# A change to a kernel

A Trainium2 kernel in raw Bass. Each change is traced through the code before it is run; then its result is given, and at the end why.

## The inputs

From the reference program:

~~~python
kernel_name = 'mk_metaformer_d1_conv_nchw1024_r4_c70659'
~~~

The reference program's inputs, by name, type and shape:

~~~text
x: float32 [8, 256, 32, 32]
L0_conv_in_proj_w: float32 [768, 256]
L0_conv_in_proj_b: float32 [768]
L0_conv_dw_w: float32 [256, 1, 3]
L0_conv_dw_b: float32 [256]
L0_conv_dbc_w: float32 [34, 256]
L0_conv_dbc_b: float32 [34]
L0_conv_A_log: float32 [2, 8]
L0_conv_Dparam: float32 [2]
L0_conv_mobius: float32 [2, 4]
L0_conv_out_proj_w: float32 [256, 256]
L0_conv_out_proj_b: float32 [256]
L0_ffn_gate_w: float32 [256, 8]
L0_ffn_gate_b: float32 [8]
L0_ffn_expert_w: float32 [8, 256, 256]
L0_ffn_expert_b: float32 [8, 256]
~~~

## The kernel

This version passes the check below. Parts that the changes do not touch are left out, as marked.

~~~python
import math
from contextlib import ExitStack
import concourse.bass as bass
from concourse import mybir
F32 = mybir.dt.float32
F32R = mybir.dt.float32r
I32 = mybir.dt.int32
U32 = mybir.dt.uint32
ALU = mybir.AluOpType
ACT = mybir.ActivationFunctionType
AX = mybir.AxisListType
P = 128
PART = 32
# ... lines 14 to 18 left out
        self.sem, self.per, self.start = sem, per, start
    def at(self, unit, k):
        return unit * self.per + k + self.start
class Chunk:
    def __init__(self, q):
        self.q, self.two, self.four = q, q % 2, q % 4
        self.turn2, self.turn4 = q // 2, q // 4
        self.row = (q + 2) % 4
class Steps:
    def __init__(self, engine, counts, unit):
        self.engine, self.counts, self.unit, self.k = engine, counts, unit, 0
    def did(self, instruction):
        instruction.then_inc(self.counts.sem, 1)
        self.k += 1
    def settle(self):
        self.engine.wait_ge(self.counts.sem, self.counts.at(self.unit, self.k))
    def end(self):
        assert self.k == self.counts.per, (self.k, self.counts.per)
def metaformer(nc, x, in_w, in_b, dw_w, dw_b, dbc_w, dbc_b, a_log, d_par, mobius, out_w, out_b,
               gate_w, gate_b, exp_w, exp_b, out):
    NB, C, H, W = x.shape
    N = H * W
    HEADS, S = a_log.shape
    E = gate_w.shape[1]
    KC = C // P
    NT = N // P
    MI = in_w.shape[0] // P
    GB = 4
    NG = NB // GB
    ST = HEADS * GB
    R = 1 + 2 * S
    RW = P + R
    HALF = N // 2
# ... lines 52 to 55 left out
    rows_d = [nc.dram_tensor(f"rows_scratch{g}", (P, NT * HEADS, GB, RW), F32).ap() for g in range(NG)]
# ... lines 57 to 61 left out
    with ExitStack() as ctx:
        def sb(name, shape, dt=F32):
            return ctx.enter_context(nc.sbuf_tensor(name, shape, dt))
# ... lines 65 to 68 left out
        def signal(name, per, start=1):
            counted.append(Signal(sem(name), per, start))
            return counted[-1]
# ... lines 72 to 93 left out
        same = sb("same", [P, P])
        before = sb("before", [P, P])
# ... lines 96 to 100 left out
        own_rows = sb("own_rows", [P, ST])
# ... lines 102 to 118 left out
        ssm = sb("ssm", [P, KC, N + 2])
        xf = sb("xf", [P, KC, N])
# ... lines 121 to 124 left out
        std = sb("std", [P, NT])
        rstd = sb("rstd", [P, NT])
        root = sb("root", [P, NT])
        euler = sb("euler", [P, HEADS * NT])
        minus = sb("minus", [P, HEADS * NT])
        dbx = sb("dbx", [P, HEADS * NT, 1 + S])
        sp = sb("sp", [P, 6, HEADS * NT])
        xr = [sb(f"xr{i}", [P, ST, RW])[:, :, :] for i in range(2)]
        xr += [v.rearrange("p a n -> p (a n)")[:, 0:ST * RW].rearrange("p (t c) -> p t c", c=RW)
               for v in (xin[:, :, :], xtm[:, :, :])]
        bct = sb("bct", [P, 2, S, ST])
        cs = sb("cs", [P, 2, ST])
        args = sb("args", [P, 2, ST, HEADS * S])
        dtri = sb("dtri", [P, ST, SUB])
        dists = sb("dists", [P, 2, ST, SUB])
        dist = [dists[:, i, :, :] for i in range(2)]
        ee = rg[:, :, :].rearrange("p a n -> p (a n)").rearrange("p (s n) -> p s n", s=S)
        dskip = sb("dskip", [P, SUB])
# ... lines 143 to 149 stand in the diff
        cr1 = sb("cr1", [P, S, ST * SUB], F32R)
        xb = [xhl[:, :, :, :], cr1[:, :, :].rearrange("p (v k q) n -> p v k (q n)", v=2, k=KC)]
        cr = [xhl[:, :, :, :].rearrange("p v k n -> p (v k n)").rearrange("p (s n) -> p s n", s=S), cr1[:, :, :]]
        kbd = sb("kbd", [P, ST, P])
        sm = sb("sm", [P, ST, P])
        hs = [sb(f"hs{i}", [P, P]) for i in range(4)]
        ysb = [sb(f"ysb{i}", [P, ST, P]) for i in range(2)]
        soft = [sb(f"soft{i}", [P, 3, TPH, E]) for i in range(2)]
        softs = sb("softs", [P, 3, TPH])
        wide = [sm[:, 4 * i:4 * i + 3, :].rearrange("p a b -> p (a b)").rearrange("p (t j e) -> p t j e", j=3, e=PART)
                for i in range(2)]
        wt = sb("wt", [3 * PART, HALF], F32R)
        expb3 = sb("expb3", [3 * PART, C], F32R)
        lgt = dists[0:E, 0, :, :].rearrange("e t n -> e (t n)")
        bank = [ctx.enter_context(nc.psum_tensor(f"bank{i}", [P, 512], F32)) for i in range(8)]
        argx = bank[0][:, SUB:SUB + 2 * P].rearrange("p (i t x) -> p i t x", i=2, t=ST)
        win_raw = ssm[:, :, :].rearrange("p k n -> p (k n)")[:, 0:MI * C].rearrange("p (m c) -> p m c", c=C)
        wout_raw = ssm[:, :, :].rearrange("p k n -> p (k n)")[:, MI * C:(MI + KC) * C].rearrange("p (m c) -> p m c", c=C)
        wexp_raw = [kbd[:, :, :].rearrange("p t n -> p (t n)"), dists[:, :, :, :].rearrange("p i t n -> p (i t n)")]
        staged = [[v.rearrange("p a c -> p (a c)").rearrange("p (t c) -> p t c", c=HEADS * RW) for v in xr[0:2]],
# ... lines 170 to 174 left out
        ties = cwt[0][:, :]
        cx = [cwt[i][:, 2 * j * NT:2 * (j + 1) * NT].rearrange("p (h t) -> p h t", t=NT)
              for i in (1, 2) for j in range(8)]
        names = ysb[0][:, 0:2, :].rearrange("p a n -> p (a n)").bitcast(U32).rearrange("p (j w) -> p j w", w=16)
        z = ssm[:, :, 0:HALF]
        tcm = ssm[:, :, HALF:2 * HALF]
        ttm = [v.rearrange("p (t c) -> p t c", c=C)
               for v in (xf[:, 0, :], ysb[0][:, :, :].rearrange("p s n -> p (s n)"))]
        xn3 = xf[:, 1, :].rearrange("p (t c) -> p t c", c=C)
# ... lines 184 to 186 left out
        x3h, x3l = ((v[:, :, HALF:2 * HALF],
                     rlf[:, i * KC * HALF:(i + 1) * KC * HALF].rearrange("p (k n) -> p k n", k=KC))
                    for i, v in enumerate((xhl[:, 0], xhl[:, 1])))
        rg0 = stage[:, :, :].rearrange("p t c -> p (t c)")[:, 0:2 * KC * HALF].rearrange("p (k n) -> p k n", n=HALF)
        y0 = ssm[:, :, HALF:2 * HALF].rearrange("p k (t c) -> p k t c", c=C)
# ... lines 192 to 222 left out
        conv_ready = signal("conv_ready", KC)
        xf_ready = signal("xf_ready", KC)
        dbc_full = signal("dbc_full", 1)
        dbc_used = signal("dbc_used", 3)
        neg_ready = signal("neg_ready", 2)
        rows_full = signal("rows_full", 4)
        rows_staged = signal("rows_staged", 4)
        rows_ready = signal("rows_ready", 4)
        soft_front = signal("soft_front", 5)
        rows_stored = [signal(f"rows_stored{i}", 32) for i in range(2)]
        res_stored = signal("res_stored", 16)
        gate_stored = signal("gate_stored", 16)
        dve1 = signal("dve1", 2 * NT)
        dve1_conv = signal("dve1_conv", KC)
        soft_steps = signal("soft_steps", 14)
        xr_ready = [signal(f"xr_ready{i}", 16 * HEADS, start=0) for i in range(4)]
        bt_ready = signal("bt_ready", 1)
        dtri_ready = signal("dtri_ready", 1)
# ... lines 241 to 247 stand in the diff
        exp_args = signal("exp_args", 1)
        w_ready = signal("w_ready", 4)
        rows_hi = signal("rows_hi", 4)
        r6_steps = signal("r6_steps", 3)
        bc_stored = signal("bc_stored", 16)
        bc_loaded = signal("bc_loaded", 16 * (1 + ST))
        dist_set = signal("dist_set", 1)
        e_ready = signal("e_ready", S)
        bc_full = [signal(f"bc_full{i}", (S + 2 - i) // 3) for i in range(3)]
        bc_used = [signal(f"bc_used{i}", (S + 1 - i) // 3) for i in range(3)]
        last_product = signal("last_product", 1)
        summed = signal("summed", S - 1)
        k_ready = signal("k_ready", 2)
# ... lines 261 to 267 stand in the diff
        cr_zero = [sem(f"cr_zero{i}") for i in range(2)]
        h_zero = sem("h_zero")
        kbd_zero = sem("kbd_zero")
        rg0_ready = sem("rg0_ready")
        rg3_ready = signal("rg3_ready", 16)
        x3_ready = signal("x3_ready", 16)
        gathered = [signal(f"gathered{i}", 16 * HEADS * TPH, start=0) for i in range(2)]
        idx3_ready = signal("idx3_ready", 1)
        idx3_step = signal("idx3_step", 3)
        res_full = [signal(f"res_full{i}", 1) for i in range(2)]
        res_free = [signal(f"res_free{i}", 1) for i in range(2)]
        y_full = [signal(f"y_full{i}", 1) for i in range(2)]
        wt_full = signal("wt_full", 1)
        wt_high = signal("wt_high", 1)
        wt_ready = signal("wt_ready", 1)
        bias_full = [signal(f"bias_full{i}", 1) for i in range(2)]
        bias_added = [signal(f"bias_added{i}", 1) for i in range(2)]
        t_full = [signal(f"t_full{i}", 1) for i in range(2)]
        t_copied = [signal(f"t_copied{i}", 1) for i in range(2)]
# ... lines 287 to 310 left out
        S_BANK, BC_BANK, A_BANK, B_BANK, SY_BANK = 0, 1, 4, 5, 6
        X_BANKS, XN_BANKS, D_BANK, R_BANKS = (0, 1, 4, 5), (4, 5, 0, 1), 7, (6, 4, 5, 6)
        WEXP_PARTS = 4
        FRONT_BANKS = (5, 4)
        def row_bank(b, f):
            return R_BANKS[f] if b + 1 < NB else (6, 6, 7, 6)[f]
        def chunks(body):
            for q in range(CHUNKS):
                body(q)
        def bc(ap, axis, n):
            shape = list(ap.shape)
            shape.insert(axis, n)
            return ap.unsqueeze(axis).broadcast_to(shape)
        def rows_of_all_stored(engine, b):
            for i in range(2):
                engine.wait_ge(rows_stored[i].sem, rows_stored[i].at((b + 1 - i) // 2, 0))
        def part_waits(engine):
            engine.sem_inc(parted, 1)
        def token_rows(dst, i):
# ... lines 330 to 335 stand in the diff
        def _(sync):
            def load_x(b):
                sync.dma_start(xin[:, :, :], x_v[b]).then_inc(xin_ready.sem, 16)
            def transposed(b):
                for i in range(2):
                    sync.wait_ge(x_full[i].sem, x_full[i].at(b, 2))
            sync.dma_start(mob[:, :, :].rearrange("p h q -> p (h q)"),
                           mobius.rearrange("h q -> (h q)").partition_broadcast(P)).then_inc(mob_in, 16)
            load_x(0)
            sync.dma_start(win_raw, in_w.rearrange("(m p) c -> p m c", p=P)).then_inc(win_in, 16)
            sync.dma_start(wout_raw, out_w.rearrange("(m p) c -> p m c", p=P)).then_inc(win_in, 16)
            sync.dma_start(dbcraw[:, :], dbc_w).then_inc(win_in, 16)
            for dst, src in (
                (inb[:, :], in_b.rearrange("(m p) -> p m", p=P)),
                (dww[:, :, :], dw_w.rearrange("(k p) o t -> p k (o t)", p=P)),
                (dwb[:, :], dw_b.rearrange("(k p) -> p k", p=P)),
                (dbcb[:, :, :].rearrange("p h r -> p (h r)"), dbc_b.partition_broadcast(P)),
                (acol[:, :, :].rearrange("p h s -> p (h s)"), a_log.rearrange("h s -> (h s)").partition_broadcast(P)),
# ... lines 354 to 358 left out
            ):
                sync.dma_start(dst, src).then_inc(small_in, 16)
# ... lines 361 to 367 left out
            def store_rows(b):
                sync.wait_ge(rows_ready.sem, rows_ready.at(b, 4))
                sync.wait_ge(rows_staged.sem, rows_staged.at(b, 4))
                for hf, v in enumerate(staged[b % 2]):
                    sync.dma_start(rows_d[b // GB][:, hf * TPH * HEADS:(hf + 1) * TPH * HEADS, b % GB, :],
                                   v.rearrange("p t (h c) -> p (t h) c", h=HEADS)).then_inc(rows_stored[b % 2].sem, 16)
            def spread(c):
                sync.wait_ge(a_free.sem, a_free.at(c.q, 1))
                sync.wait_ge(bc_loaded.sem, bc_loaded.at(c.q, 0))
                sync.dma_start(bc_d[c.two], r6[:, :, :].bitcast(F32)).then_inc(bc_stored.sem, 16)
# ... lines 378 to 381 left out
                src = bc_d[c.two].rearrange("(s t) r c -> t r s c", t=ST)
                for t in range(ST):
                    sync.dma_start(cr[c.two][6 * t:6 * t + 6, :, t * SUB:(t + 1) * SUB].bitcast(F32),
                                   src[t, :, :, P:P + SUB]).then_inc(bc_loaded.sem, 16)
                sync.dma_start(bl[c.two][0:6 * ST, :, :].bitcast(F32), bc_d[c.two].rearrange("(s t) r c -> t r s c", t=ST)[
# ... lines 387 to 421 left out
            def store_y(c):
                for h in range(HEADS):
                    sync.wait_ge(y2_used[h].sem, y2_used[h].at(c.q, 1))
                sync.dma_start(y_d[c.q // NT][c.q % NT], ysb[c.two][:, :, :]).then_inc(
                    y_stored[c.two].sem, 16)
            def body(q):
# ... lines 428 to 435 left out
                if q == CHUNKS - 2:
                    for h in range(HEADS):
                        sync.wait_ge(y2_full[h].sem, y2_full[h].at(q - 2, 1))
# ... lines 439 to 465 left out
        def _(pool):
# ... lines 467 to 502 left out
            pool.memset(ssm[:, :, 0:1], 0.0).then_inc(pads_done, 1)
            pool.memset(ssm[:, :, N + 1:N + 2], 0.0).then_inc(pads_done, 1)
# ... lines 505 to 539 left out
            def steps_and_rows(b):
                half = TPH * HEADS
                for hf, v in enumerate(staged[b % 2]):
# ... lines 543 to 545 left out
                for hf, v in enumerate(staged[b % 2]):
                    rows = v.rearrange("p t (h c) -> p (t h) c", h=HEADS)
                    pool.wait_ge(rows_ready.sem, rows_ready.at(b, hf + 1))
                    pool.tensor_tensor(rows[:, :, P + 1:P + 1 + S], dbx[:, hf * half:(hf + 1) * half, 1:1 + S],
                                       bc(rows[:, :, P], 2, S), ALU.mult).then_inc(rows_ready.sem, 1)
# ... lines 551 to 566 left out
            def batch(b):
# ... lines 568 to 576 left out
                if b == WEXP_PARTS:
                    pool.memset(kbd[:, :, :], 0.0).then_inc(kbd_zero, 1)
# ... lines 579 to 582 left out
            def gather_rows(c):
                part_waits(pool)
                for i in range(2):
                    pool.indirect_dma_start(
                        out=token_rows(xr[c.row], i), out_offset=None,
                        in_=rows_d[c.q // NT].rearrange("p n b c -> (p n) (b c)"),
                        in_offset=bass.IndirectOffsetOnAxis(ap=turn[:, c.q % NT, i:i + 1], axis=0)).then_inc(
                        xr_ready[c.row].sem, 16)
            def up_to_token(c):
                pool.wait_ge(xr_ready[c.row].sem, xr_ready[c.row].at(c.turn4, 32))
# ... lines 593 to 598 left out
            rows_of_all_stored(pool, GB)
# ... lines 600 to 612 left out
            def add_state(c, s):
# ... lines 614 to 620 left out
                tiles = (v.rearrange("p (t n) -> p t n", n=SUB) for v in (ksum[c.two], ee[:, s, :]))
# ... lines 622 to 624 left out
            def gather_first(hf, pieces):
# ... lines 626 to 629 left out
                for t, h in pieces:
                    dst = y0[:, t // 2, t % 2, :] if hf == 0 else xtm[:, t, :]
                    pool.indirect_dma_start(
                        out=dst[:, h * P:(h + 1) * P], out_offset=None,
# ... lines 634 to 640 left out
            def body(q):
# ... lines 642 to 646 left out
                if q and q + 3 < CHUNKS:
                    if q + 3 == NT:
                        rows_of_all_stored(pool, NB)
                    for h in range(HEADS):
                        pool.wait_ge(y2_full[h].sem, y2_full[h].at(q - 1, 1))
# ... lines 652 to 661 left out
                if q == CHUNKS - 1:
                    for h in range(HEADS):
                        pool.wait_ge(y2_full[h].sem, y2_full[h].at(q - 2, 1))
                    gather_first(1, [(t, h) for t in range(TPH, NT) for h in range(HEADS)])
            chunks(body)
            def gather(b, hf):
                pool.wait_ge(idx3_ready.sem, idx3_ready.at(b, 1))
                part_waits(pool)
                for t in range(hf * TPH, (hf + 1) * TPH):
                    for h in range(HEADS):
                        pool.indirect_dma_start(
                            out=xtm[:, t, h * P:(h + 1) * P], out_offset=None,
                            in_=y_d[b // GB].rearrange("q p s c -> (q p s) c"),
                            in_offset=bass.IndirectOffsetOnAxis(ap=idxu[:, h, t:t + 1], axis=0)).then_inc(
                            gathered[hf].sem, 16)
            def z_of(b, hf):
                v = 2 * b + hf
                cols = slice(hf * HALF, (hf + 1) * HALF)
# ... lines 680 to 691 left out
            for b in range(NB - 2):
                if b:
                    front3(b, 1, True)
                if b + 2 == GB:
# ... lines 696 to 702 left out
        def _(act):
# ... lines 704 to 708 left out
            def copy_x(b):
                for f in range(4):
                    act.wait_ge(x_full[f % 2].sem, x_full[f % 2].at(b, f // 2 + 1))
                    act.activation(xtm[:, 2 * f:2 * f + 2, :].rearrange("p t c -> p (t c)"),
                                   bank[X_BANKS[f]][:, :], ACT.Copy).then_inc(x_copied[f % 2].sem, 1)
            def high_part(b, par):
                for f in range(4):
                    hf, k = f // 2, f % 2
                    act.wait_ge(xn1_full[k].sem, xn1_full[k].at(b, hf + 1))
                    act.activation(xb[par][:, 0, k, hf * HALF:(hf + 1) * HALF], bank[XN_BANKS[f]][:, :],
                                   ACT.Copy).then_inc(xh_ready.sem, 1)
            def silu_of(b, m):
                for hf in range(2):
                    act.wait_ge(mm_full[hf].sem, mm_full[hf].at(b, m + 1))
                    dst = (ssm[:, m, 1 + hf * HALF:1 + (hf + 1) * HALF] if m < KC
                           else rg[:, m - KC, hf * HALF:(hf + 1) * HALF])
                    act.activation(dst, bank[2 + hf][:, :], ACT.Silu, bias=inb[:, m:m + 1]).then_inc(
                        mm_used[hf].sem, 1)
            def middle_tap(b, k):
# ... lines 728 to 730 left out
                act.activation(xf[:, k, :], ssm[:, k, 1:N + 1], ACT.Identity, bias=dwb[:, k:k + 1],
                               scale=dww[:, k, 1:2]).then_inc(tap_ready.sem, 1)
            def silu_xf(b, k):
                act.wait_ge(conv_ready.sem, conv_ready.at(b, k + 1))
                act.activation(xf[:, k, :], xf[:, k, :], ACT.Silu).then_inc(xf_ready.sem, 1)
# ... lines 736 to 739 left out
            def stage_rows(b, lo, hi):
                act.wait_ge(rows_stored[b % 2].sem, rows_stored[b % 2].at(b // 2, 0))
                for f in range(lo, hi):
                    act.wait_ge(rows_full.sem, rows_full.at(b, f + 1))
                    act.activation(staged[b % 2][f // 2][:, 2 * (f % 2):2 * (f % 2) + 2, :].rearrange("p t (h c) -> p (t h) c", h=HEADS)[:, :, 0:P],
                                   bank[row_bank(b, f)][:, :].rearrange("p (j c) -> p j c", c=P), ACT.Copy).then_inc(
                        rows_staged.sem, 1)
            def high_experts(j):
                act.wait_ge(wexp_in, 16 * max(2, j + 1))
                act.activation(wexp[0][:, 4 * j:4 * j + 4, :], wexp_raw[j % 2], ACT.Copy).then_inc(wexp_high, 1)
            def rows_high(c):
                act.wait_ge(a_full.sem, a_full.at(c.q, 1))
                act.wait_ge(h_ready.sem, h_ready.at(c.q, 0))
                act.activation(dec[:, :], bank[A_BANK][:, 2 * P:2 * P + 1], ACT.Exp).then_inc(dec_ready.sem, 1)
                act.wait_ge(bc_stored.sem, bc_stored.at(c.q, 0))
                for i in range(2):
                    o = SUB * i
                    act.activation(r6[:, 3 * i:3 * i + 2, o:o + SUB], bc(bank[A_BANK][0:S * ST, o:o + SUB], 1, 2),
                                   ACT.Copy).then_inc(rows_hi.sem, 1)
                    act.activation(r6[:, 3 * i:3 * i + 3:2, P:P + SUB],
                                   bc(bank[A_BANK][0:S * ST, P + o:P + o + SUB], 1, 2),
                                   ACT.Copy).then_inc(rows_hi.sem, 1)
            def block_decays(c):
                act.wait_ge(args_ready.sem, args_ready.at(c.q, 1))
                act.wait_ge(w_ready.sem, w_ready.at(c.q, 0))
                act.wait_ge(h_ready.sem, h_ready.at(c.q, 0))
# ... lines 766 to 772 stand in the diff
                for hf, v in enumerate(staged[b % 2]):
                    act.dma_start(rows_d[b // GB][:, hf * TPH * HEADS:(hf + 1) * TPH * HEADS, b % GB, :],
                                  v.rearrange("p t (h c) -> p (t h) c", h=HEADS)).then_inc(rows_stored[b % 2].sem, 16)
            def batch(b):
                par, ahead = b % 2, b + 1 < NB
                act.wait_ge(conv_ready.sem, conv_ready.at(b, 0))
                silu_of(b, 0)
                middle_tap(b, 0)
                if ahead:
                    copy_x(b + 1)
                silu_of(b, 1)
                middle_tap(b, 1)
                act.wait_ge(res_stored.sem, res_stored.at(b, 0))
                silu_of(b, 2)
                silu_xf(b, 0)
                silu_of(b, 3)
                if 1 <= b <= WEXP_PARTS:
                    high_experts(b - 1)
                silu_xf(b, 1)
# ... lines 792 to 802 left out
                if not ahead:
# ... lines 804 to 806 left out
                    act.activation(cr[1][:, S // 2:S, :], bc(kbd[:, 0:GB, :].rearrange("p t n -> p (t n)"), 1, S // 2),
                                   ACT.Copy).then_inc(cr_zero[1], 1)
# ... lines 809 to 818 left out
            def decays(c, lo, hi):
                for s in range(lo, hi):
                    if s == 0:
                        act.wait_ge(dist_set.sem, dist_set.at(c.q, 1))
                    if c.q == 0 and s in (0, S // 2):
                        act.wait_ge(*((res_stored.sem, res_stored.at(NB, 0)) if s == 0 else
                                      (gate_stored.sem, gate_stored.at(NB, 0))))
                    elif c.q and s < S - 1:
                        act.wait_ge(summed.sem, summed.at(c.q - 1, s + 1))
                    elif c.q:
                        act.wait_ge(last_product.sem, last_product.at(c.q, 0))
                    act.activation(ee[:, s, :], dist[c.two].rearrange("p t n -> p (t n)"), ACT.Exp,
                                   scale=aown[:, s:s + 1]).then_inc(e_ready.sem, 1)
            def up_to_token(c):
                act.wait_ge(xr_ready[c.row].sem, xr_ready[c.row].at(c.turn4, 32))
                act.wait_ge(b_full.sem, b_full.at(c.q, 0))
                for t in range(ST):
                    last = act.activation(dtri[:, t, :], tri[:, :], ACT.Copy, scale=dt_of(c)[:, t:t + 1])
                last.then_inc(dtri_ready.sem, 1)
            def y_rows(c, h):
                act.wait_ge(y_stored[c.two].sem, y_stored[c.two].at(c.turn2, 0))
# ... lines 840 to 853 stand in the diff
                if q + 1 < CHUNKS:
                    rows_high(Chunk(q + 1))
# ... lines 856 to 862 stand in the diff
                    decays(c, 2, 4)
# ... lines 864 to 870 stand in the diff
                    columns(Chunk(q + 1))
            def z_high(v):
                for k in range(KC):
                    act.wait_ge(z_ready.sem, z_ready.at(v, k + 1))
                    act.activation(zh[:, k, :], z[:, k, :], ACT.Copy).then_inc(zh_ready.sem, 1)
            def silu_t(v, banks):
                for m in range(KC):
                    act.wait_ge(m3_full[m].sem, m3_full[m].at(v, 1))
                    act.activation(tcm[:, m, :], bank[banks[m]][:, :], ACT.Silu,
                                   bias=outb[:, m:m + 1]).then_inc(m3_free[m].sem, 1)
            def copy_t(v, par, banks):
                for f in range(2):
                    act.wait_ge(t_full[f].sem, t_full[f].at(v, 1))
                    act.activation(ttm[par][:, 2 * f:2 * f + 2, :].rearrange("p t c -> p (t c)"), bank[banks[f]][:, :],
                                   ACT.Copy).then_inc(t_copied[f].sem, 1)
            def deviation3(v):
                act.wait_ge(stats3.sem, stats3.at(v, 1))
                act.activation(std[:, 0:TPH], mv[:, 0:TPH, 1], ACT.Sqrt).then_inc(std3.sem, 1)
            def x3_high(v, par, banks):
                for k in range(KC):
                    act.wait_ge(xn_full[k].sem, xn_full[k].at(v, 1))
                    act.activation(x3h[par][:, k, :], bank[banks[k]][:, :], ACT.Copy).then_inc(x3h_ready.sem, 1)
            def gate_exp(v, par):
                act.wait_ge(m3_full[0].sem, m3_full[0].at(v, 2))
                act.activation(lgt, bank[2][0:E, :], ACT.Copy).then_inc(m3_free[0].sem, 1)
                act.wait_ge(soft_in.sem, soft_in.at(v, 1))
                act.activation(soft[par][:, 1], soft[par][:, 0], ACT.Exp).then_inc(soft_exp.sem, 1)
            columns(Chunk(0))
            for q in range(CHUNKS - 2):
                body(q)
            def last_chunks():
                c, last = Chunk(CHUNKS - 2), Chunk(CHUNKS - 1)
                decays(c, 0, 2)
# ... lines 904 to 917 stand in the diff
                deviation3(0)
                x3_high(0, 0, FRONT_BANKS)
                y_rows(last, 0)
                gate_exp(0, 0)
                y_rows(last, 1)
            last_chunks()
            def front3(v, par):
                z_high(v)
                silu_t(v, (2, 3))
                copy_t(v, par, (0, 1))
                deviation3(v)
                x3_high(v, par, (0, 1))
                gate_exp(v, par)
            def step3(v, par, ahead):
                act.wait_ge(wt_full.sem, wt_full.at(v, 1))
                act.activation(wt[:, :], bank[1][0:3 * PART, :], ACT.Copy).then_inc(wt_high.sem, 1)
                if ahead:
                    front3(v + 1, 1 - par)
                act.wait_ge(out_stored.sem, out_stored.at(v, 0))
                for k in range(KC):
                    act.wait_ge(res_full[k].sem, res_full[k].at(v, 1))
                    act.activation(osb[:, k, :], bank[k][:, :], ACT.Copy).then_inc(res_free[k].sem, 1)
            with act.Fori(0, NB - 1) as b:
                step3(2 * b, 0, True)
                step3(2 * b + 1, 1, True)
            step3(2 * NB - 2, 0, True)
            step3(2 * NB - 1, 1, False)
        @block.tensor
        def _(pe):
# ... lines 947 to 958 left out
            def weights():
                pe.wait_ge(win_in, 48)
                for k in range(KC):
                    kc = slice(k * P, (k + 1) * P)
                    one, two = bank[2 + 4 * k], bank[3 + 4 * k]
# ... lines 964 to 966 left out
                    for m in range(4, MI):
                        last = pe.transpose(two[:, (m - 4) * P:(m - 3) * P], win_raw[:, m, kc], ident[:, :])
                    last.then_inc(weights_t, 1)
                    for m in range(KC):
                        last = pe.transpose(two[:, (2 + m) * P:(3 + m) * P], wout_raw[:, m, kc], ident[:, :])
# ... lines 972 to 986 left out
            def in_proj(b, par, lo, hi):
                for m in range(lo, hi):
                    for hf in range(2):
                        cols = slice(hf * HALF, (hf + 1) * HALF)
# ... lines 991 to 994 left out
                        for n, (w, v) in enumerate(split3(win, (xb[par][:, 0], xb[par][:, 1]))):
# ... lines 996 to 999 left out
            def dbc_by_tokens(b):
                pe.wait_ge(xf_ready.sem, xf_ready.at(b, KC))
                pe.wait_ge(dbc_used.sem, dbc_used.at(b, 0))
                for t in range(NT):
                    for k in range(KC):
                        last = pe.matmul(bank[D_BANK][:, t * HEADS * R:(t + 1) * HEADS * R], xf[:, k, t * P:(t + 1) * P],
                                         wdbc[:, k, :], start=(k == 0), stop=(k == KC - 1))
                last.then_inc(dbc_full.sem, 1)
            def rows_by_tokens(b, lo, hi):
                for f in range(lo, hi):
# ... lines 1010 to 1017 left out
                    for i in range(2):
                        t = 2 * f + i
                        for h in range(HEADS):
                            last = pe.transpose(bank[row_bank(b, f)][:, (HEADS * i + h) * P:(HEADS * i + h + 1) * P],
                                                xf[:, h, t * P:(t + 1) * P], ident[:, :])
                    last.then_inc(rows_full.sem, 1)
            def sums_of(c):
                pe.wait_ge(xr_ready[c.row].sem, xr_ready[c.row].at(c.turn4, 32))
# ... lines 1026 to 1028 left out
                if c.q > 1:
                    pe.wait_ge(h_ready.sem, h_ready.at(c.q - 2, 2))
# ... lines 1031 to 1033 left out
            def rows_of(c):
                pe.wait_ge(bt_ready.sem, bt_ready.at(c.q, 1))
                pe.wait_ge(args_ready.sem, args_ready.at(c.q, 1))
                pe.wait_ge(a_free.sem, a_free.at(c.q, 0))
                part_waits(pe)
                for i in range(2):
                    pe.transpose(bank[A_BANK][0:S * ST, i * P:(i + 1) * P], bct[:, i].rearrange("p s t -> p (s t)"),
                                 ident[:, :])
                pe.matmul(bank[A_BANK][:, 2 * P:2 * P + 1], args[:, 0, :, :].rearrange("p t c -> p (t c)"), ends[:, :],
# ... lines 1043 to 1050 left out
            def states(c):
# ... lines 1052 to 1054 left out
                for g in range(4):
                    rows = slice(PART * g, PART * (g + 1))
                    for e in range(2):
                        last = pe.matmul(bank[S_BANK][rows, 3 * P:4 * P], bwx[:, e * P + PART * g:e * P + PART * (g + 1)],
                                         xr[c.row][:, 2 * g + e, 0:P], start=(e == 0), stop=(e == 1))
                last.then_inc(st_full.sem, 1)
            def columns(c):
                pe.wait_ge(a_free.sem, a_free.at(c.q, 1))
                pe.transpose(bank[A_BANK][:, 0:P], cw[:, :], ident[:, :]).then_inc(a_full.sem, 1)
# ... lines 1064 to 1086 left out
                    states(Chunk(0))
                    columns(Chunk(0))
            pe.wait_ge(pool_setup, 8)
            x_by_tokens(0)
            weights()
            pe.wait_ge(weights_split, 1)
            normalised_x(0)
            pe.wait_ge(weights_split, 2)
            for b in range(NB):
                batch(b)
            def products(c, lo, hi):
                for s in range(lo, hi):
                    if s == 0:
                        pe.wait_ge(bc_loaded.sem, bc_loaded.at(c.q + 1, 0))
                    if c.q == 0 and s in (1, 2):
                        pe.wait_ge(mm_used[s - 1].sem, mm_used[s - 1].at(NB, 0))
                    if s == 1:
                        pe.wait_ge(k_ready.sem, k_ready.at(c.q, 0))
                    pe.wait_ge(bc_used[s % 3].sem, bc_used[s % 3].at(c.q, s // 3))
# ... lines 1106 to 1120 stand in the diff
                products(c, 0, 1)
                if q + 1 < CHUNKS:
                    rows_of(Chunk(q + 1))
                    times_of(Chunk(q + 1))
                products(c, 1, 4)
                if q == CHUNKS - 2:
                    first_y_by_channels(0)
                if q:
                    y_of(Chunk(q - 1), 0)
                else:
                    rows_by_tokens(NB - 1, 0, 1)
                if q == CHUNKS - 1:
                    out_proj(0, FRONT_BANKS)
                products(c, 4, 6)
                if q == CHUNKS - 2:
                    first_y_by_channels(1)
                if q:
                    y_of(Chunk(q - 1), 1)
                else:
# ... lines 1140 to 1146 left out
            def transpose_tiles(dst, src):
                for i in range(TPH):
                    last = pe.transpose(dst[:, i * P:(i + 1) * P], src(i), ident[:, :])
# ... lines 1150 to 1164 left out
            def out_proj(v, banks=(2, 3)):
                pe.wait_ge(zl_ready.sem, zl_ready.at(v, KC))
                if banks == FRONT_BANKS:
                    pe.wait_ge(a_free.sem, a_free.at(CHUNKS, 0))
                for m in range(KC):
                    pe.wait_ge(m3_free[m].sem, m3_free[m].at(v, 0))
                    for n, (w, x_) in enumerate(split3(wout, (zh, zl))):
# ... lines 1172 to 1191 left out
            def logits(v, par):
# ... lines 1193 to 1195 left out
                for n, (w, x_) in enumerate(split3(wgate, (x3h[par], x3l[par]))):
# ... lines 1197 to 1207 left out
            def weights_by_experts(v, par):
# ... lines 1209 to 1212 left out
                transpose_tiles(bank[1][0:3 * PART, :],
# ... lines 1214 to 1222 left out
            def experts(v, par, lo, hi):
                for n8 in range(lo, hi):
                    ep, i = divmod(n8, TPH)
                    pe.wait_ge(r3_free[i].sem, r3_free[i].at(v, ep))
                    for n, (w, x_) in enumerate(split3(wexp, (x3h[par], x3l[par]))):
# ... lines 1228 to 1267 left out
            y_of(Chunk(CHUNKS - 1), 0)
# ... lines 1269 to 1272 left out
            y_of(Chunk(CHUNKS - 1), 1)
            experts(0, 0, 1, 2)
            for h in range(HEADS):
                pe.wait_ge(y2_used[h].sem, y2_used[h].at(CHUNKS, 0))
# ... lines 1277 to 1283 left out
        def _(dve):
# ... lines 1285 to 1291 left out
            X, Y, NR, NI, DR, DI, T1, T2, DEN = cx[0:9]
# ... lines 1293 to 1301 left out
            def high_weights():
                dve.wait_ge(weights_t, 7)
                for k in range(KC):
                    one, two = bank[2 + 4 * k], bank[3 + 4 * k]
                    for w, src in ((win[0][:, k, 0:512], one[:, :]), (win[0][:, k, 512:MI * P], two[:, 0:MI * P - 512]),
                                   (wout[0][:, k, :], two[:, 2 * P:4 * P])):
# ... lines 1308 to 1310 left out
            def low_weights_of_all():
                own.settle()
                last = KC - 1
                for k in range(KC):
                    one, two = bank[2 + 4 * k], bank[3 + 4 * k]
                    for w, hi, src in ((win[1][:, k, 0:512], win[0][:, k, 0:512], one[:, :]),
                                       (win[1][:, k, 512:MI * P], win[0][:, k, 512:MI * P], two[:, 0:MI * P - 512]),
                                       (wout[1][:, k, :], wout[0][:, k, :], two[:, 2 * P:4 * P])):
# ... lines 1319 to 1321 left out
            def constants():
                dve.wait_ge(small_in, 16 * SMALL)
                own.did(dve.tensor_copy(wgate[0][:, :, :], gateraw[:, :, :]))
                own.settle()
                own.did(dve.tensor_tensor(wgate[1][:, :, :], gateraw[:, :, :], wgate[0][:, :, :].bitcast(F32),
                                          ALU.subtract))
                dve.wait_ge(pool_setup, 22)
                dve.wait_ge(act_setup, 2)
                ts(acol[:, :, :], acol[:, :, :], -1.0, None, ALU.mult)
                for h in range(HEADS):
                    own.did(dve.memset(acol[h * SUB:(h + 1) * SUB, 1 - h, :], 0.0))
                own.did(dve.tensor_tensor(ends[:, :], ident[:, SUB - 1:SUB], ident[:, P - 1:P], ALU.add))
                own.did(dve.tensor_copy(identr[:, :], ident[:, :]))
                own.settle()
                own.did(dve.tensor_tensor(aown[:, :], acol[:, 0, :], acol[:, 1, :], ALU.add))
                for h in range(HEADS):
                    rr = slice(SUB * h, SUB * h + SUB)
                    dve.tensor_scalar(dskip[rr, :], ident[rr, rr], dpar[rr, h:h + 1], None, ALU.mult).then_inc(
# ... lines 1340 to 1345 stand in the diff
                own.settle()
                ts(big[:, :], tri[:, :], -BIG, BIG, ALU.mult, ALU.add)
                own.did(dve.tensor_copy(bigr[:, :, :], bc(big[:, :], 1, ST)))
                own.did(dve.memset(expb3[:, :].bitcast(F32), 0.0))
                own.settle()
                for j in (0, 2):
                    own.did(dve.tensor_copy(expb3[j * PART:j * PART + E, :], expb[:, :]))
                own.settle()
                own.did(dve.tensor_tensor(expb3[PART:PART + E, :], expb[:, :], expb3[0:E, :].bitcast(F32),
                                          ALU.subtract))
                own.settle()
                dve.memset(softs[:, :, :], 0.0).then_inc(consts_ready, 1)
            def scores():
                dve.wait_ge(act_setup, 1)
                own.did(dve.reciprocal(T2[:, :, 0], rooted))
                own.settle()
                tt(mob[:, :, :], mob[:, :, :], bc(T2[:, :, 0], 2, 4), ALU.mult)
                ts(ia[:, :], itok[:, :], W - 1, None, ALU.bitwise_and)
                for h in range(HEADS):
                    ts(X[:, h, :], ia[:, :], 2.0 / (W - 1), -1.0, ALU.mult, ALU.add)
# ... lines 1366 to 1370 left out
                tt(NR, X, coef(0), ALU.mult)
                tt(NR, NR, coef(1), ALU.add)
                tt(NI, Y, coef(0), ALU.mult)
                tt(DR, X, coef(2), ALU.mult)
# ... lines 1375 to 1410 left out
            def low_parts(b, par):
                for f in range(4):
                    hf, k = f // 2, f % 2
                    cols = slice(hf * HALF, (hf + 1) * HALF)
# ... lines 1415 to 1418 left out
            def convolve(b, k):
                dve.wait_ge(tap_ready.sem, tap_ready.at(b, k + 1))
                dve.scalar_tensor_tensor(xf[:, k, :], ssm[:, k, 0:N], dww[:, k, 0:1], xf[:, k, :],
                                         ALU.mult, ALU.add).then_inc(dve1_conv.sem, 1)
                dve.wait_ge(dve1_conv.sem, dve1_conv.at(b, k + 1))
                dve.scalar_tensor_tensor(xf[:, k, :], ssm[:, k, 2:N + 2], dww[:, k, 2:3], xf[:, k, :],
                                         ALU.mult, ALU.add).then_inc(conv_ready.sem, 1)
            def dbc_in(b):
# ... lines 1427 to 1429 left out
                rows = bank[D_BANK][:, 0:NT * HEADS * R].rearrange("p (t h r) -> p t h r", h=HEADS, r=R)
                dve.tensor_tensor(dbx[:, :, :].rearrange("p (t h) r -> p t h r", h=HEADS), rows[:, :, :, 0:1 + S],
                                  bc(dbcb[:, :, 0:1 + S], 1, NT), ALU.add).then_inc(dbc_used.sem, 1)
                for hf, v in enumerate(staged[b % 2]):
                    dve.tensor_tensor(v.rearrange("p t (h c) -> p t h c", h=HEADS)[:, :, :, P + 1 + S:RW],
                                      rows[:, hf * TPH:(hf + 1) * TPH, :, 1 + S:R], bc(dbcb[:, :, 1 + S:R], 1, TPH),
# ... lines 1436 to 1452 left out
            def places(h):
                own.did(dve.tensor_reduce(idxb[:, h, :], racc[:, h, :, :], AX.X, ALU.add))
# ... lines 1455 to 1462 left out
            def rows_by_rank():
# ... lines 1464 to 1468 left out
                own.did(dve.scalar_tensor_tensor(idxb[:, :, :], idxf[:, :, :], float(GB - SUB * ST), idxb[:, :, :],
# ... lines 1470 to 1506 left out
            def flatten(c):
                dve.wait_ge(xr_ready[c.row].sem, xr_ready[c.row].at(c.turn4, 32))
                if c.q:
                    dve.wait_ge(a_full.sem, a_full.at(c.q - 1, 1))
                dve.tensor_copy(bct[:, :, :, :].rearrange("p v s t -> p t v s"),
                                xr[c.row][:, :, P + 1:RW].rearrange("p t (v s) -> p t v s", v=2)).then_inc(bt_ready.sem, 1)
# ... lines 1513 to 1523 left out
            def distances(c):
                d = dist[c.two][:, :, :]
# ... lines 1526 to 1529 left out
            def rows_low(c):
                dve.wait_ge(rows_hi.sem, rows_hi.at(c.q, 4))
                src = bank[A_BANK][0:S * ST, :]
                for dst, hi, part in ((r6[:, 2, 0:SUB], r6[:, 0, 0:SUB], src[:, 0:SUB]),
                                      (r6[:, 5, SUB:P], r6[:, 3, SUB:P], src[:, SUB:P]),
                                      (r6[:, 1, P:P + SUB], r6[:, 0, P:P + SUB], src[:, P:P + SUB])):
                    dve.tensor_tensor(dst, part, hi.bitcast(F32), ALU.subtract).then_inc(r6_steps.sem, 1)
                dve.wait_ge(r6_steps.sem, r6_steps.at(c.q, 3))
                dve.tensor_tensor(r6[:, 4, P:P + SUB], src[:, P + SUB:2 * P], r6[:, 3, P:P + SUB].bitcast(F32),
                                  ALU.subtract).then_inc(a_free.sem, 1)
            def weigh(c):
# ... lines 1541 to 1544 left out
                by_pairs = bwx[:, :].rearrange("p (e k) -> p e k", e=2)[:, :, 0:P].rearrange("p e (g x) -> p e g x", x=PART)
                by_tiles = cw[:, :].rearrange("p (t x) -> p t x", x=HEADS * S)
                for h in range(HEADS):
                    rr, own_cols = slice(SUB * h, SUB * h + SUB), slice(h * S, (h + 1) * S)
                    dve.tensor_tensor(by_pairs[rr, :, :, own_cols],
                                      xr[c.row][rr, :, P + 1:P + 1 + S].rearrange("p (g e) s -> p e g s", e=2),
                                      argx[rr, 1, :, own_cols].rearrange("p (g e) s -> p e g s", e=2),
                                      ALU.mult).then_inc(w_ready.sem, 1)
                    dve.tensor_tensor(by_tiles[rr, :, own_cols], xr[c.row][rr, :, P + 1 + S:RW],
                                      argx[rr, 0, :, own_cols], ALU.mult).then_inc(w_ready.sem, 1)
            def next_states(c):
                dve.wait_ge(dec_ready.sem, dec_ready.at(c.q, 1))
                dve.wait_ge(st_full.sem, st_full.at(c.q, 1))
                now, then, add = hs[c.four], hs[(c.four + 1) % 4], bank[S_BANK][:, 3 * P:4 * P]
                dve.scalar_tensor_tensor(now[SUB:P, :], now[0:SUB, :], dec[0:SUB, :], add[0:SUB, :],
                                         ALU.mult, ALU.add).then_inc(h_ready.sem, 1)
                dve.wait_ge(h_ready.sem, h_ready.at(c.q, 1))
                if c.q % NT == NT - 1:
                    dve.memset(then[0:SUB, :], 0.0).then_inc(h_ready.sem, 1)
                else:
                    dve.scalar_tensor_tensor(then[0:SUB, :], now[SUB:P, :], dec[SUB:P, :], add[SUB:P, :],
                                             ALU.mult, ALU.add).then_inc(h_ready.sem, 1)
# ... lines 1567 to 1575 left out
            def whole_kernel(c):
                dve.wait_ge(summed.sem, summed.at(c.q, S - 1))
                dve.wait_ge(last_product.sem, last_product.at(c.q, 1))
                if c.q:
                    for i in range(2):
                        dve.wait_ge(y2_full[i].sem, y2_full[i].at(c.q - 1, 1))
                for i in range(2):
                    rr = slice(SUB * i, SUB * i + SUB)
                    dve.tensor_tensor(kbd[rr, :, rr], ksum[c.two][rr, :].rearrange("p (s n) -> p s n", s=ST),
# ... lines 1585 to 1617 left out
            def next_rows(b):
# ... lines 1619 to 1621 left out
                dve.tensor_scalar(jump[:, :], batch_no[:, :], float(GB), float(-GB), ALU.is_equal,
# ... lines 1623 to 1672 left out
            def softmax_in(own, v, par):
# ... lines 1674 to 1678 left out
                own.did(dve.tensor_reduce(softs[:, 0, :], sf[:, 0], AX.X, ALU.max))
# ... lines 1680 to 1682 left out
            def softmax_out(own, v, par):
                sf = soft[par]
                dve.wait_ge(soft_exp.sem, soft_exp.at(v, 1))
                own.did(dve.tensor_reduce(softs[:, 0, :], sf[:, 1], AX.X, ALU.add))
# ... lines 1687 to 1693 left out
                own.did(dve.tensor_reduce(softs[:, 0, :], sf[:, 1], AX.X, ALU.add))
# ... lines 1695 to 1703 left out
            def low_weights(v):
                low = slice(2 * PART, 3 * PART)
# ... lines 1706 to 1715 left out
            def add_experts(v, par, pair):
                units = [divmod(n8, TPH) for n8 in (2 * pair, 2 * pair + 1)]
                for ep, i in units:
# ... lines 1719 to 1721 left out
                    if pair in (3, 4) and i % 2 == 0:
# ... lines 1723 to 1726 left out
                for n, (ep, i) in enumerate(units):
                    dve.wait_ge(dve3_ffn.sem, dve3_ffn.at(v, 2 * pair + n + 1))
# ... lines 1729 to 1786 left out
            dve.memset(hs[0][0:SUB, :], 0.0).then_inc(h_zero, 1)
# ... lines 1788 to 1830 left out
~~~

## The check

Each version is built for the chip and then run in the instruction-level simulator with its race detector on. The run must end, and the outputs must be finite and agree with the reference within bounds. A version can fail by a data race, a semaphore race, a deadlock, NaN or inf, wrong values, a read of memory that it has not written, or a refusal by the build. The simulator fills memory that was never written with NaN and refuses most reads of bytes that still belong to an earlier tile. The race detector takes semaphore waits and drains, with what follows from them, as order. Queue order serves between TensorE's matmuls and transposes, except in the row-tile case below; on another engine it does not order a compute instruction's write after an earlier compute instruction's read, whatever the distance. It also counts as data races, when nothing orders them, two engines on one PSUM bank and 32-partition quadrant, reads included; two matmuls from different row tiles of one tiling mode into one bank and quadrant; and two Pool instructions in which different Q7 cores both read or both write the same 16 partitions, the cores being counted from each operand's start partition. A wait on an engine's compute instruction covers its earlier compute instructions. Most reads of SBUF or PSUM bytes last written under another tensor's name are refused, padding included.

## Change 1, to the kernel above

~~~diff
--- before.py
+++ after.py
@@ -143,7 +143,8 @@
         bwx = sb("bwx", [P, 2 * (P + 16)])
         cw = sb("cw", [P, P])
         cwt = [sb(f"cwt{i}", [P, P]) for i in range(4)]
-        hx = [xf[:, i, :].rearrange("p (t c) -> p t c", c=P) for i in range(2)]
+        cwo = [[v[:, i * P:(i + 1) * P] for i in range(4)] for v in (ssm[:, 0, :], xf[:, 1, :])]
+        odd = sb("odd", [P, 2])
         dec = sb("dec", [P, 1])
         r6 = sb("r6", [S * ST, 6, P + SUB], F32R)
         bl = [sb(f"bl{i}", [P, S, P], F32R) for i in range(2)]
@@ -241,7 +242,7 @@
         s_full = signal("s_full", 1)
         s_free = signal("s_free", 1)
         a_full = signal("a_full", 2)
-        a_free = signal("a_free", 2)
+        a_free = signal("a_free", 3)
         b_full = signal("b_full", 1)
         dec_ready = signal("dec_ready", 1)
         args_ready = signal("args_ready", 1)
@@ -261,7 +262,6 @@
         st_full = signal("st_full", 1)
         dskip_ready = sem("dskip_ready")
         y2_full = [signal(f"y2_full{i}", 1) for i in range(2)]
-        hx_ready = signal("hx_ready", 1)
         y2_used = [signal(f"y2_used{i}", 1) for i in range(2)]
         h_ready = signal("h_ready", 2)
         y_stored = [signal(f"y_stored{i}", 16) for i in range(2)]
@@ -330,6 +330,8 @@
             return dst[:, i * GB:(i + 1) * GB, :].rearrange("p b c -> p (b c)")
         def dt_of(c):
             return xr[c.row][:, :, P]
+        def odd_columns(c):
+            return cwo[c.q > NT][c.four]
         def split3(hi_lo_w, hi_lo_x):
             return ((hi_lo_w[0], hi_lo_x[0]), (hi_lo_w[0], hi_lo_x[1]), (hi_lo_w[1], hi_lo_x[0]))
         @block.sync
@@ -766,7 +768,9 @@
                 act.activation(argx[:, :, :, :], args[:, :, :, :], ACT.Exp).then_inc(exp_args.sem, 1)
             def columns(c):
                 act.wait_ge(a_full.sem, a_full.at(c.q, 2))
-                act.activation(cwt[c.four][:, :], bank[A_BANK][:, 0:P], ACT.Copy).then_inc(a_free.sem, 1)
+                for i, v in enumerate((cwt[c.four][:, :], odd_columns(c))):
+                    act.activation(v, bank[A_BANK][:, 0:P], ACT.Copy, scale=odd[:, i:i + 1]).then_inc(
+                        a_free.sem, 1)
             def store_rows(b):
                 act.wait_ge(rows_ready.sem, rows_ready.at(b, 4))
                 act.wait_ge(rows_staged.sem, rows_staged.at(b, 4))
@@ -840,14 +844,6 @@
                 act.wait_ge(y2_full[h].sem, y2_full[h].at(c.q, 1))
                 act.activation(ysb[c.two][:, h * GB:(h + 1) * GB, :].rearrange("p t c -> p (t c)"),
                                bank[SY_BANK + h][:, :], ACT.Copy).then_inc(y2_used[h].sem, 1)
-            def states_by_tile(c):
-                act.wait_ge(h_ready.sem, h_ready.at(c.q, 2))
-                if c.q > 1:
-                    for h in range(HEADS):
-                        act.wait_ge(y2_full[h].sem, y2_full[h].at(c.q - 2, 1))
-                for t in range(ST):
-                    last = act.activation(hx[c.two][:, t, :], hs[c.four][:, :], ACT.Copy, scale=own_rows[:, t:t + 1])
-                last.then_inc(hx_ready.sem, 1)
             def body(q):
                 c = Chunk(q)
                 decays(c, 0, 2)
@@ -856,7 +852,6 @@
                     block_decays(Chunk(q + 1))
                 if q:
                     decays(c, 2, S)
-                    states_by_tile(c)
                     for h in range(HEADS):
                         y_rows(Chunk(q - 1), h)
                 else:
@@ -864,7 +859,6 @@
                     stage_rows(NB - 1, 0, 1)
                     decays(c, 4, S)
                     stage_rows(NB - 1, 1, 4)
-                    states_by_tile(c)
                 if q + 2 < CHUNKS:
                     up_to_token(Chunk(q + 2))
                 if q + 1 < CHUNKS:
@@ -904,14 +898,12 @@
                 rows_high(last)
                 block_decays(last)
                 decays(c, 2, S)
-                states_by_tile(c)
                 for h in range(HEADS):
                     y_rows(Chunk(CHUNKS - 3), h)
                 z_high(0)
                 columns(last)
                 decays(last, 0, S)
                 silu_t(0, FRONT_BANKS)
-                states_by_tile(last)
                 for h in range(HEADS):
                     y_rows(c, h)
                 copy_t(0, 0, FRONT_BANKS)
@@ -1106,15 +1098,19 @@
                     pe.matmul(bank[BC_BANK + s % 3][:, :], bl[c.two][:, s, :], cr[c.two][:, s, :], start=True,
                               stop=True).then_inc(bc_full[s % 3].sem, 1)
             def y_of(c, i):
-                pe.wait_ge(hx_ready.sem, hx_ready.at(c.q, 1))
+                pe.wait_ge(h_ready.sem, h_ready.at(c.q, 1))
                 pe.wait_ge(k_ready.sem, k_ready.at(c.q, 2))
                 pe.wait_ge(y2_used[i].sem, y2_used[i].at(c.q, 0))
                 dst = bank[SY_BANK + i]
-                pe.matmul(dst[:, :], cwt[c.four][:, :], hx[c.two][:, GB * i:GB * (i + 1), :].rearrange("p t c -> p (t c)"),
-                          start=True, stop=False, skip_group_check=True)
-                for b in range(GB):
-                    last = pe.matmul(dst[:, b * P:(b + 1) * P], kbd[:, GB * i + b, :], xr[c.row][:, GB * i + b, 0:P],
-                                     start=False, stop=(b == GB - 1), skip_group_check=True)
+                for pair in range(2):
+                    g = 2 * i + pair
+                    rows = slice(PART * g, PART * (g + 1))
+                    for b, own in ((2 * pair, cwt[c.four]), (2 * pair + 1, odd_columns(c))):
+                        pe.matmul(dst[:, b * P:(b + 1) * P], own[rows, :], hs[c.four][rows, :],
+                                  start=(b == 0), stop=False, skip_group_check=True)
+                    for b in (2 * pair, 2 * pair + 1):
+                        last = pe.matmul(dst[:, b * P:(b + 1) * P], kbd[:, GB * i + b, :], xr[c.row][:, GB * i + b, 0:P],
+                                         start=False, stop=(b == GB - 1), skip_group_check=True)
                 last.then_inc(y2_full[i].sem, 1)
             def body(q):
                 c = Chunk(q)
@@ -1340,6 +1336,8 @@
                         dskip_ready, 1)
                 own.did(dve.tensor_reduce(own_rows[:, :], ident[:, :].rearrange("p (t x) -> p t x", x=2 * S), AX.X,
                                           ALU.add))
+                own.settle()
+                own.did(dve.tensor_reduce(odd[:, :], own_rows[:, :].rearrange("p (g e) -> p e g", e=2), AX.X, ALU.add))
                 for i in range(2):
                     r = slice(SUB * i, SUB * i + SUB)
                     own.did(dve.tensor_copy(tri[r, :], cumu[r, r]))
~~~

### Trace

1. Hunks in order.
 - `hx` (all of `xf`) goes. `cwo` arrives: four [P,128] slices of `ssm[:, 0, 0:512]` and four of `xf[:, 1, 0:512]`. `odd` [P,2] is new.
 - `a_free` goes from 2 to 3 per chunk.
 - `hx_ready` is removed.
 - `odd_columns(c)` picks `cwo[c.q > NT][c.four]`.
 - `columns` makes two scaled copies of `bank[A_BANK][:, 0:P]`, each incrementing `a_free`.
 - `states_by_tile` and its four calls are removed.
 - `y_of` waits on `h_ready` instead, and uses 32-row matmuls on `cwt`/`cwo` and `hs` into banks 6 and 7.
 - `constants` adds a settle and a reduce into `odd`.

2. Values. S=8, since `own_rows` splits 128 columns of `ident` into ST=8 blocks of 2·S=16. `own_rows[p,t]` is 1 for p in 16t..16t+15. `"p (g e) -> p e g"` reduced over g gives `odd[:,0]`=1 on even tiles and `odd[:,1]`=1 on odd tiles. Tile t=4i+b lies in rows 32g..32g+31 with g=2i+b//2, as `g = 2 * i + pair` says. For i=1, b=3: g=3, rows 96..127, odd columns keep 112..127, which is tile 7. The old product `cwt` × (`hs` masked by tile) equals the new one, the mask having moved to the other factor.

3. Accumulation. Bank 6+i gets `start=(b == 0)`, true only for pair 0, b=0. By the Trainium skill's PSUM page this clears the bits of the whole bank on the quadrants written; M=128, so all four. Columns of b=1, 2 and 3 then overwrite on first write and add with the `kbd` matmul. No later start cuts an open sum. For pair 1 the bits of columns 256..511 are still clear, so its first matmuls overwrite. This closes on `start=(b == 0)` being met once.

4. Do two row tiles meet in one bank? For i=0 the order is: rows 0..31 twice, full 128-row `kbd` twice, rows 32..63 twice, full twice. The 32-row tiles g=0 and g=1 both write bank 6, all quadrants. They are never neighbours. Each full-height `kbd` matmul uses every row group and is of another tiling mode, so queue order puts it after g=0 and before g=1. The order between the two tiles rests on that chain. It holds if the detector follows order through the full-height matmul, which the stated rule (queue order between TensorE's matmuls and transposes except across row tiles of one tiling mode in one bank and quadrant) supports. This is the main remaining risk. The operands share the start partition 32g, and the output starts at partition 0, which is a legal tile position.

5. `a_free` counts. `at(u,k)` is 3u+k+1. Chunk u: `rows_low` gives 1, `columns` 2. Printed waits: `spread` and PE `columns` at (q,1) need `rows_low`; `rows_of` at (q,0) needs 3q increments, all copies of chunk q-1; `out_proj` at (CHUNKS,0) needs all 3·CHUNKS. ACT's two increments come after `a_full.at(c.q, 2)`, itself after `a_free` (q,1), so increments of the two engines do not mix. No printed wait uses k=2.

6. `y_of` used to learn through `hx_ready` that `cwt` was written. Is this lost? `y_of(c)` runs in PE body c+1, after `rows_of(Chunk(c+2))`, whose wait `a_free.at(c+2, 0)` covers `columns(c+1)` and so `columns(c)`. For c=CHUNKS-2, `rows_of(CHUNKS-1)` in the previous body waited at (CHUNKS-1,0). For the last chunk, `out_proj(0, FRONT_BANKS)` waited `a_free.at(CHUNKS, 0)` before `y_of`. All cases close.

7. `hx_ready(0)` also followed `stage_rows(NB - 1, 1, 4)`, which reads banks 6 and 7 by `row_bank` (6,6,7,6). Can `y_of(0,0)` now overwrite bank 6 too early? PE body 1 first runs `rows_of(Chunk(2))`, waiting for `columns(Chunk(1))`, the last act of ACT body 0, issued after `stage_rows`. A wait on an ACT compute instruction covers its earlier compute instructions, so the reads are done. Closed.

8. `hs` reads. `now[0:SUB]` is written by the previous chunk's second increment (or the `h_zero` memset, earlier on DVE); `now[SUB:P]` by the first increment of this one. `h_ready.at(c.q, 1)` covers both. For q=8 the memset of chunk 7 is its second increment, also covered.

9. Who holds back the overwrite of `hs[c.four]`, now that PE reads it? Rows 0..63 are rewritten by `next_states(c+3)`. `whole_kernel(c+1)` waits for `y2_full` of chunk c on both banks, and it precedes `next_states(c+3)` on DVE if no more than one chunk of lead exists; the call order is not printed, but PE's `sums_of(c+3)` follows in a similar way. With four buffers the distance is ample.

10. Ring reuse of `cwt`/`cwo`. `columns(c+4)` runs in ACT body c+3; `y_rows(c)` in body c+1 waited for `y2_full` of chunk c. For chunk 15, buffer 3, last used by 11, `y_rows(11)` is long past. Closed.

11. `ssm[:, 0, 0:512]` at first write, `columns(Chunk(0))`, after ACT `batch(NB-1)`. Earlier readers: `middle_tap` on ACT itself and `convolve` on DVE. ACT queue order does not order its own write after its own read. But `middle_tap` gives `tap_ready`, DVE waits for it and gives `conv_ready`, and `silu_xf(NB-1, k)` waits for that before `columns(0)`. Both readers are ordered.

12. `ssm` at the far end. q=0..8 use it; `y_of(8)` runs in PE body 9. `z` shares columns 0..511, and its first value depends on `first_y_by_channels(0)` in PE body 14, so its writer must follow PE work later than `y_of(8)`. `y0` occupies 512..1023, disjoint from `cwo`, which ends at 512. The hidden lines could hold another user; none of the printed aliases does.

13. `xf[:, 1, 0:512]` serves q=9..15. The last-batch transposes read it in PE body 0, and ACT waited on `rows_full`. The old `hx[1]` held all of `xf[:, 1, :]` for odd chunks from 1 to 15, so any writer of `xn3` already had to follow `y_of(15)`; the new reads are by the same `y_of`. Closed by that old live range.

14. `odd`: `own.settle()` puts the reduce after `own_rows` lands. ACT reads it in `columns(0)`, far behind DVE work that it waited for (`conv_ready`). A [P,1] scale with `ACT.Copy` is already used in `up_to_token`. Every `odd` lane is written. One more `own.did` would matter only if setup checked a total through `end`; that line is left out. `odd` itself holds 8 bytes a partition.

15. Removed ACT waits: `h_ready` (q,2) and `y2_full` (q-2). `rows_high` and `block_decays` carry their own `h_ready.at(c.q, 0)`, and `y_rows` its `y2_full`. In place of `hx_ready`, PE now waits for older DVE work, so no cycle appears.

16. Weighing. No certain fault was found. The riskiest new access is the g=2i+1 row tile into the bank that g=2i wrote; the full-height `kbd` matmuls between them close it. Next is `ssm` as storage for `cwo`, closed by `silu_xf`'s wait and by the late `z`. The forecast is a pass, with doubt left for the hidden setup count and the detector's view of row tiles.

Verdict before the run: it passes the check (chance of passing: 79 in 100).

### Result

The version failed with a data race.

~~~text
PsumBankConflict: PSUM bank conflict (core 0): PE WRITE(bank6) and the earlier PE WRITE(bank6) both use PSUM bank 6, partitions 0-31, and nothing orders them: the earlier instruction is PE instruction #1159 and engine PE is only synchronized with PE instructions through #1149. PSUM collision: two Tensor Engine matmuls from different row tiles (stationary operands at SBUF partitions 0 and 32, tiling mode 32x128) write the same PSUM bank quadrant (partitions 0-127 and 0-127) without ordering. The PE array runs different row tiles of one tiling mode concurrently; on trn2 this is NRT error 1004 (PSUM_COLLISION) at 4 or more fp32 columns per matmul and silently wrong sums at 1-2 columns.
Prior Instruction I-5120 :  PE Matmult out=[dt.float32@bank6_set+128:[[512, 128], [1, 128]]] in=[dt.float32@hs0_set:[[128, 32], [1, 128]], dt.float32@ssm_set:[[2052, 32], [1, 128]]] start_tensor_calc=False stop_tensor_calc=False tile_size=(32, 128) tile_position=(0, 0) 
Current Instruction I-5123 :  PE Matmult out=[dt.float32@bank6_set+256:[[512, 128], [1, 128]]] in=[dt.float32@hs0_set+4096:[[128, 32], [1, 128]], dt.float32@cwt0_set+4096:[[128, 32], [1, 128]]] start_tensor_calc=False stop_tensor_calc=False tile_size=(32, 128) tile_position=(32, 0) 
~~~

## Trying a fix

The message names two PE writes of bank6: #1159, with stationary rows from partition 0 (`ssm`, columns 128 to 255), and the current one, with rows from partition 32 (`cwt0`, columns 256 to 383), both 32x128. PE is synchronized only through #1149. In `y_of(c, i)` they are pair 0's odd matmul, g=0, and pair 1's first, g=1. Step 4 let the full-height `kbd` matmuls between them serve as order, but queue order does not hold across row tiles of one tiling mode in one bank and quadrant. The line `for pair in range(2):` set this off; in bank 7, g=2 and g=3 have the same slip. Each bank needs both row groups, so a repair must supply a completion wait or an explicit drain between them. An increment on pair 0's last row-tile matmul covers both of its row-tile matmuls and leaves the `kbd` pair before the wait.

~~~diff
--- before.py
+++ after.py
@@ -263,4 +263,5 @@
         dskip_ready = sem("dskip_ready")
         y2_full = [signal(f"y2_full{i}", 1) for i in range(2)]
+        row_tile = signal("row_tile", 2)
         y2_used = [signal(f"y2_used{i}", 1) for i in range(2)]
         h_ready = signal("h_ready", 2)
@@ -1106,7 +1107,11 @@
                     g = 2 * i + pair
                     rows = slice(PART * g, PART * (g + 1))
+                    if pair:
+                        pe.wait_ge(row_tile.sem, row_tile.at(c.q, i + 1))
                     for b, own in ((2 * pair, cwt[c.four]), (2 * pair + 1, odd_columns(c))):
-                        pe.matmul(dst[:, b * P:(b + 1) * P], own[rows, :], hs[c.four][rows, :],
-                                  start=(b == 0), stop=False, skip_group_check=True)
+                        last = pe.matmul(dst[:, b * P:(b + 1) * P], own[rows, :], hs[c.four][rows, :],
+                                         start=(b == 0), stop=False, skip_group_check=True)
+                    if pair == 0:
+                        last.then_inc(row_tile.sem, 1)
                     for b in (2 * pair, 2 * pair + 1):
                         last = pe.matmul(dst[:, b * P:(b + 1) * P], kbd[:, GB * i + b, :], xr[c.row][:, GB * i + b, 0:P],
~~~

Each `y_of` call gives one increment, and calls run in the order (q, 0), (q, 1), so `at(c.q, i + 1)` with two per chunk is exact. Between chunks, `y2_used` already orders the row tiles of a bank. The new signal takes the place of `hx_ready`, so the semaphore total does not grow. The increments that `y_of` gives and the waits are all on PE in program order, so no cycle arises. Doubt remains over `ssm` and `xf` as storage in later chunks, which this failure may have hidden. Chance of passing: 84 in 100.

The patched version passed the check.

The pass confirms that a completion wait between the row tiles removes the race in bank 6, and in bank 7, which shares the loop. It cures the fault and keeps both masked copies and the direct reads of `hs`. It makes PE wait, before pair 1, until pair 0's row tile completes. The doubts over `ssm` and `xf` brought no failure; the patched version was not run on a chip.

## Why change 1 failed

The check's own text decides the case: queue order serves between TensorE's matmuls and transposes, except across row tiles of one tiling mode in one bank and quadrant, and it sets no condition on what stands between them. Before the change, `y_of` sent only full-height matmuls into these banks, so queue order was enough.

The PSUM page of the Trainium skill leaves synchronizing row tiles on one bank to software and gives error 1004 as measured for such writes. Whether two full-array matmuls in between already keep them apart on a chip is not settled here, so harm there is unclear.

The trace in hindsight. Step 4 found the exact pair and then closed it: "Each full-height `kbd` matmul uses every row group and is of another tiling mode, so queue order puts it after g=0 and before g=1." It assumed that two queue-order links through a full-height matmul add up to an order between the tiles. The printed loop showed `rows` moving to the next row group in the same `dst`, with no `wait_ge` after those at the top of `y_of`. Step 16 repeated the closure.

Step 9 ended loosely. It rested the reuse of `hs` on a call order that it had not established and on "the distance is ample", which is not an order. The printed lines do hold one: `next_states(c+3)` waits for `dec_ready`, which ACT gives in `rows_high(c+3)`, after `y_rows(c)` waited for `y2_full` of both banks. The patched version keeps those four buffers and passes.

To carry over. When one matmul is split into row tiles of one tiling mode that write the same PSUM bank and quadrant, look for a semaphore wait on the earlier tile before the later one. Full-height matmuls between them on the PE queue do not count as order for this check.
